# Pacing the per-chunk row gathers that the GpSimd queue issues in `gat_experts`

A Trainium2 kernel in raw Bass, reviewed for correctness before it was run.

## The reference

~~~python
import numpy as np
import jax
import jax.numpy as jnp
def _softmax(x, axis=-1):
    return jax.nn.softmax(x, axis=axis)
def _gelu(x):
    return jax.nn.gelu(x, approximate=True)
def _silu(x):
    return jax.nn.silu(x)
def _sigmoid(x):
    return jax.nn.sigmoid(x)
def _layernorm(x, axis=-1, eps=1e-05):
    m = jnp.mean(x, axis=axis, keepdims=True)
    v = jnp.var(x, axis=axis, keepdims=True)
    return (x - m) / jnp.sqrt(v + eps)
def _scatter_add(tgt, idx, src, axis=0):
    return tgt.at[idx].add(src)
def _segment_sum(src, seg, n):
    return jax.ops.segment_sum(src, seg, n)
kernel_name = 'mk_gps_d1_gnn_r8_853ba5'
def setup_inputs(seed: int=0):
    np.random.seed(seed)
    _w = jnp.asarray
    def _rec_inputs():
        import jax
        import jax.numpy as jnp
        _gk = jax.random.key(seed)
        x = -0.0003713 + 1 * jax.random.normal(jax.random.fold_in(_gk, 1), (12500, 256), jnp.float32)
        src = jax.random.randint(jax.random.fold_in(_gk, 2), (200000,), 0, 12500, jnp.int32)
        dst = jax.random.randint(jax.random.fold_in(_gk, 3), (200000,), 0, 12500, jnp.int32)
        _o = jnp.argsort(dst, stable=True)
        src = src[_o]
        dst = dst[_o]
        return (x, src, dst)
    x, src, dst = _rec_inputs()
    def _L0_gnn_setup():
        import jax, jax.numpy as jnp
        import numpy as np
        N_NODES = 6250
        N_EDGES = 100000
        D_IN = 256
        D_OUT = 256
        BN_EPS = 1e-05
        def _forward(x, edge_index, w1, b1, gamma, beta, w2, b2, w_gcn, b_gcn):
            n = x.shape[0]
            h = x @ w1.T + b1
            mean = jnp.mean(h, axis=0)
            var = jnp.var(h, axis=0)
            h = (h - mean) * jax.lax.rsqrt(var + BN_EPS) * gamma + beta
            h = jax.nn.relu(h)
            h = h @ w2.T + b2
            xw = h @ w_gcn.T
            src = jnp.concatenate([edge_index[0], jnp.arange(n, dtype=edge_index.dtype)])
            dst = jnp.concatenate([edge_index[1], jnp.arange(n, dtype=edge_index.dtype)])
            deg = jax.ops.segment_sum(jnp.ones_like(dst, dtype=xw.dtype), dst, num_segments=n)
            dinv = jnp.where(deg > 0, jax.lax.rsqrt(jnp.maximum(deg, 1.0)), 0.0)
            norm = dinv[src] * dinv[dst]
            msgs = xw[src] * norm[:, None]
            out = jax.ops.segment_sum(msgs, dst, num_segments=n) + b_gcn
            return out
        key = jax.random.key(seed)
        ks = jax.random.split(key, 8)
        x = jax.random.normal(ks[0], (N_NODES, D_IN), dtype=jnp.float32)
        edge_index = jax.random.randint(ks[1], (2, N_EDGES), 0, N_NODES, dtype=jnp.int64)
        s1 = 1.0 / np.sqrt(D_IN)
        s2 = 1.0 / np.sqrt(D_OUT)
        w1 = jax.random.uniform(ks[2], (D_OUT, D_IN), jnp.float32, -s1, s1)
        b1 = jax.random.uniform(ks[3], (D_OUT,), jnp.float32, -s1, s1)
        gamma = jnp.ones((D_OUT,), jnp.float32)
        beta = jnp.zeros((D_OUT,), jnp.float32)
        w2 = jax.random.uniform(ks[4], (D_OUT, D_OUT), jnp.float32, -s2, s2)
        b2 = jax.random.uniform(ks[5], (D_OUT,), jnp.float32, -s2, s2)
        w_gcn = jax.random.uniform(ks[6], (D_OUT, D_OUT), jnp.float32, -s2, s2)
        b_gcn = jnp.zeros((D_OUT,), jnp.float32)
        return {'x': x, 'edge_index': edge_index, 'w1': w1, 'b1': b1, 'gamma': gamma, 'beta': beta, 'w2': w2, 'b2': b2, 'w_gcn': w_gcn, 'b_gcn': b_gcn}
    _L0_gnn_all = _L0_gnn_setup()
    _L0_gnn_in = {k: v for k, v in _L0_gnn_all.items() if k in ('w1', 'b1', 'gamma', 'beta', 'w2', 'b2', 'w_gcn', 'b_gcn')}
    del _L0_gnn_all
    def _L0_mix_setup():
        import jax, jax.numpy as jnp
        import numpy as np
        D_MODEL = 256
        NUM_HEADS = 8
        DEPTH = D_MODEL // NUM_HEADS
        B, L = (32, 512)
        def _feature_map(x):
            return jax.nn.elu(x) + 1.0
        key = jax.random.key(seed)
        ks = jax.random.split(key, 9)
        sc = 1.0 / np.sqrt(D_MODEL)
        return {'x': jax.random.normal(ks[0], (B, L, D_MODEL), dtype=jnp.float32), 'wq': jax.random.normal(ks[1], (D_MODEL, D_MODEL), dtype=jnp.float32) * sc, 'bq': jnp.zeros((D_MODEL,), dtype=jnp.float32), 'wk': jax.random.normal(ks[2], (D_MODEL, D_MODEL), dtype=jnp.float32) * sc, 'bk': jnp.zeros((D_MODEL,), dtype=jnp.float32), 'wv': jax.random.normal(ks[3], (D_MODEL, D_MODEL), dtype=jnp.float32) * sc, 'bv': jnp.zeros((D_MODEL,), dtype=jnp.float32), 'wo': jax.random.normal(ks[4], (D_MODEL, D_MODEL), dtype=jnp.float32) * sc, 'bo': jnp.zeros((D_MODEL,), dtype=jnp.float32)}
    _L0_mix_all = _L0_mix_setup()
    _L0_mix_in = {k: v for k, v in _L0_mix_all.items() if k in ('wq', 'bq', 'wk', 'bk', 'wv', 'bv', 'wo', 'bo')}
    del _L0_mix_all
    def _L0_ffn_setup():
        import jax, jax.numpy as jnp
        import numpy as np
        B, N, D = (16, 512, 256)
        NUM_EXPERTS, TOP_K, HEADS = (4, 2, 4)
        N_EDGES = 131072
        LN_EPS = 1e-05
        def _layernorm(x, g, b):
            mu = x.mean(-1, keepdims=True)
            var = ((x - mu) ** 2).mean(-1, keepdims=True)
            return (x - mu) * jax.lax.rsqrt(var + LN_EPS) * g + b
        def _forward(x, edge_index, W_gat, att_src, att_dst, b_gat, ln_gamma, ln_beta, W1, b1, W2, b2):
            Bc, Nc, Dc = x.shape
            M = Bc * Nc
            x_flat = x.reshape(M, Dc)
            h = (x_flat @ W_gat).reshape(M, HEADS, NUM_EXPERTS)
            loops = jnp.arange(M, dtype=edge_index.dtype)
            src = jnp.concatenate([edge_index[0], loops])
            dst = jnp.concatenate([edge_index[1], loops])
            a_src = (h * att_src).sum(-1)
            a_dst = (h * att_dst).sum(-1)
            e = jax.nn.leaky_relu(a_src[src] + a_dst[dst], negative_slope=0.2)
            e_max = jax.ops.segment_max(e, dst, num_segments=M)
            ee = jnp.exp(e - e_max[dst])
            denom = jax.ops.segment_sum(ee, dst, num_segments=M)
            alpha = ee / (denom[dst] + 1e-16)
            msg = h[src] * alpha[:, :, None]
            agg = jax.ops.segment_sum(msg, dst, num_segments=M).reshape(M, HEADS * NUM_EXPERTS) + b_gat
            scores = _layernorm(agg, ln_gamma, ln_beta).reshape(M, HEADS, NUM_EXPERTS).mean(1)
            scores = scores.reshape(Bc, Nc, NUM_EXPERTS)
            topk_s, topk_i = jax.lax.top_k(scores, TOP_K)
            w = jax.nn.softmax(topk_s, axis=-1)
            out = jnp.zeros_like(x)
            for ei in range(NUM_EXPERTS):
                g = jnp.where(topk_i == ei, w, 0.0).sum(-1)
                hh = jax.nn.gelu(x @ W1[ei] + b1[ei], approximate=False)
                out = out + g[..., None] * (hh @ W2[ei] + b2[ei])
            return out
        key = jax.random.key(seed)
        ks = jax.random.split(key, 8)
        s = 0.05
        return {'x': jax.random.normal(ks[0], (B, N, D), jnp.float32), 'W_gat': jax.random.normal(ks[1], (D, HEADS * NUM_EXPERTS), jnp.float32) * s, 'att_src': jax.random.normal(ks[2], (HEADS, NUM_EXPERTS), jnp.float32) * s, 'att_dst': jax.random.normal(ks[3], (HEADS, NUM_EXPERTS), jnp.float32) * s, 'b_gat': jnp.zeros((HEADS * NUM_EXPERTS,), jnp.float32), 'ln_gamma': jnp.ones((HEADS * NUM_EXPERTS,), jnp.float32), 'ln_beta': jnp.zeros((HEADS * NUM_EXPERTS,), jnp.float32), 'W1': jax.random.normal(ks[4], (NUM_EXPERTS, D, 2 * D), jnp.float32) * s, 'b1': jnp.zeros((NUM_EXPERTS, 2 * D), jnp.float32), 'W2': jax.random.normal(ks[5], (NUM_EXPERTS, 2 * D, D), jnp.float32) * s, 'b2': jnp.zeros((NUM_EXPERTS, D), jnp.float32), 'edge_index': jax.random.randint(ks[6], (2, N_EDGES), 0, B * N, jnp.int32)}
    _L0_ffn_all = _L0_ffn_setup()
    _L0_ffn_in = {k: v for k, v in _L0_ffn_all.items() if k in ('W_gat', 'att_src', 'att_dst', 'b_gat', 'ln_gamma', 'ln_beta', 'W1', 'b1', 'W2', 'b2', 'edge_index')}
    del _L0_ffn_all
    return {'x': x, 'src': src, 'dst': dst, 'L0_gnn_w1': _L0_gnn_in['w1'], 'L0_gnn_b1': _L0_gnn_in['b1'], 'L0_gnn_gamma': _L0_gnn_in['gamma'], 'L0_gnn_beta': _L0_gnn_in['beta'], 'L0_gnn_w2': _L0_gnn_in['w2'], 'L0_gnn_b2': _L0_gnn_in['b2'], 'L0_gnn_w_gcn': _L0_gnn_in['w_gcn'], 'L0_gnn_b_gcn': _L0_gnn_in['b_gcn'], 'L0_mix_wq': _L0_mix_in['wq'], 'L0_mix_bq': _L0_mix_in['bq'], 'L0_mix_wk': _L0_mix_in['wk'], 'L0_mix_bk': _L0_mix_in['bk'], 'L0_mix_wv': _L0_mix_in['wv'], 'L0_mix_bv': _L0_mix_in['bv'], 'L0_mix_wo': _L0_mix_in['wo'], 'L0_mix_bo': _L0_mix_in['bo'], 'L0_ffn_W_gat': _L0_ffn_in['W_gat'], 'L0_ffn_att_src': _L0_ffn_in['att_src'], 'L0_ffn_att_dst': _L0_ffn_in['att_dst'], 'L0_ffn_b_gat': _L0_ffn_in['b_gat'], 'L0_ffn_ln_gamma': _L0_ffn_in['ln_gamma'], 'L0_ffn_ln_beta': _L0_ffn_in['ln_beta'], 'L0_ffn_W1': _L0_ffn_in['W1'], 'L0_ffn_b1': _L0_ffn_in['b1'], 'L0_ffn_W2': _L0_ffn_in['W2'], 'L0_ffn_b2': _L0_ffn_in['b2'], 'L0_ffn_edge_index': _L0_ffn_in['edge_index']}
def reference(x, src, dst, L0_gnn_w1, L0_gnn_b1, L0_gnn_gamma, L0_gnn_beta, L0_gnn_w2, L0_gnn_b2, L0_gnn_w_gcn, L0_gnn_b_gcn, L0_mix_wq, L0_mix_bq, L0_mix_wk, L0_mix_bk, L0_mix_wv, L0_mix_bv, L0_mix_wo, L0_mix_bo, L0_ffn_W_gat, L0_ffn_att_src, L0_ffn_att_dst, L0_ffn_b_gat, L0_ffn_ln_gamma, L0_ffn_ln_beta, L0_ffn_W1, L0_ffn_b1, L0_ffn_W2, L0_ffn_b2, L0_ffn_edge_index):
    import jax
    import jax.numpy as jnp
    def _L0_gnn_ref(x, edge_index, w1, b1, gamma, beta, w2, b2, w_gcn, b_gcn):
        import jax, jax.numpy as jnp
        import numpy as np
        N_NODES = 6250
        N_EDGES = 100000
        D_IN = 256
        D_OUT = 256
        BN_EPS = 1e-05
        def _forward(x, edge_index, w1, b1, gamma, beta, w2, b2, w_gcn, b_gcn):
            n = x.shape[0]
            h = x @ w1.T + b1
            mean = jnp.mean(h, axis=0)
            var = jnp.var(h, axis=0)
            h = (h - mean) * jax.lax.rsqrt(var + BN_EPS) * gamma + beta
            h = jax.nn.relu(h)
            h = h @ w2.T + b2
            xw = h @ w_gcn.T
            src = jnp.concatenate([edge_index[0], jnp.arange(n, dtype=edge_index.dtype)])
            dst = jnp.concatenate([edge_index[1], jnp.arange(n, dtype=edge_index.dtype)])
            deg = jax.ops.segment_sum(jnp.ones_like(dst, dtype=xw.dtype), dst, num_segments=n)
            dinv = jnp.where(deg > 0, jax.lax.rsqrt(jnp.maximum(deg, 1.0)), 0.0)
            norm = dinv[src] * dinv[dst]
            msgs = xw[src] * norm[:, None]
            out = jax.ops.segment_sum(msgs, dst, num_segments=n) + b_gcn
            return out
        return _forward(x, edge_index, w1, b1, gamma, beta, w2, b2, w_gcn, b_gcn)
    def _L0_mix_ref(x, wq, bq, wk, bk, wv, bv, wo, bo):
        import jax, jax.numpy as jnp
        import numpy as np
        D_MODEL = 256
        NUM_HEADS = 8
        DEPTH = D_MODEL // NUM_HEADS
        B, L = (32, 512)
        def _feature_map(x):
            return jax.nn.elu(x) + 1.0
        b, l, _ = x.shape
        q = (x @ wq + bq).reshape(b, l, NUM_HEADS, DEPTH)
        k = (x @ wk + bk).reshape(b, l, NUM_HEADS, DEPTH)
        v = (x @ wv + bv).reshape(b, l, NUM_HEADS, DEPTH)
        q = _feature_map(q)
        k = _feature_map(k)
        kv = jnp.einsum('blhd,blhe->bhde', k, v)
        k_sum = jnp.sum(k, axis=1)
        qkv = jnp.einsum('blhd,bhde->blhe', q, kv)
        normalizer = jnp.einsum('blhd,bhd->blh', q, k_sum) + 1e-06
        out = qkv / normalizer[..., None]
        out = out.reshape(b, l, D_MODEL)
        return out @ wo + bo
    def _L0_ffn_ref(x, W_gat, att_src, att_dst, b_gat, ln_gamma, ln_beta, W1, b1, W2, b2, edge_index):
        import jax, jax.numpy as jnp
        import numpy as np
        B, N, D = (16, 512, 256)
        NUM_EXPERTS, TOP_K, HEADS = (4, 2, 4)
        N_EDGES = 131072
        LN_EPS = 1e-05
        def _layernorm(x, g, b):
            mu = x.mean(-1, keepdims=True)
            var = ((x - mu) ** 2).mean(-1, keepdims=True)
            return (x - mu) * jax.lax.rsqrt(var + LN_EPS) * g + b
        def _forward(x, edge_index, W_gat, att_src, att_dst, b_gat, ln_gamma, ln_beta, W1, b1, W2, b2):
            Bc, Nc, Dc = x.shape
            M = Bc * Nc
            x_flat = x.reshape(M, Dc)
            h = (x_flat @ W_gat).reshape(M, HEADS, NUM_EXPERTS)
            loops = jnp.arange(M, dtype=edge_index.dtype)
            src = jnp.concatenate([edge_index[0], loops])
            dst = jnp.concatenate([edge_index[1], loops])
            a_src = (h * att_src).sum(-1)
            a_dst = (h * att_dst).sum(-1)
            e = jax.nn.leaky_relu(a_src[src] + a_dst[dst], negative_slope=0.2)
            e_max = jax.ops.segment_max(e, dst, num_segments=M)
            ee = jnp.exp(e - e_max[dst])
            denom = jax.ops.segment_sum(ee, dst, num_segments=M)
            alpha = ee / (denom[dst] + 1e-16)
            msg = h[src] * alpha[:, :, None]
            agg = jax.ops.segment_sum(msg, dst, num_segments=M).reshape(M, HEADS * NUM_EXPERTS) + b_gat
            scores = _layernorm(agg, ln_gamma, ln_beta).reshape(M, HEADS, NUM_EXPERTS).mean(1)
            scores = scores.reshape(Bc, Nc, NUM_EXPERTS)
            topk_s, topk_i = jax.lax.top_k(scores, TOP_K)
            w = jax.nn.softmax(topk_s, axis=-1)
            out = jnp.zeros_like(x)
            for ei in range(NUM_EXPERTS):
                g = jnp.where(topk_i == ei, w, 0.0).sum(-1)
                hh = jax.nn.gelu(x @ W1[ei] + b1[ei], approximate=False)
                out = out + g[..., None] * (hh @ W2[ei] + b2[ei])
            return out
        return _forward(x, edge_index, W_gat, att_src, att_dst, b_gat, ln_gamma, ln_beta, W1, b1, W2, b2)
    edge_index = jnp.stack([src, dst])
    xn = _layernorm(x, axis=-1)
    x = x + _L0_gnn_ref(xn, edge_index, L0_gnn_w1, L0_gnn_b1, L0_gnn_gamma, L0_gnn_beta, L0_gnn_w2, L0_gnn_b2, L0_gnn_w_gcn, L0_gnn_b_gcn) + _L0_mix_ref(xn[None], L0_mix_wq, L0_mix_bq, L0_mix_wk, L0_mix_bk, L0_mix_wv, L0_mix_bv, L0_mix_wo, L0_mix_bo)[0]
    x = x + _L0_ffn_ref(_layernorm(x, axis=-1)[None], L0_ffn_W_gat, L0_ffn_att_src, L0_ffn_att_dst, L0_ffn_b_gat, L0_ffn_ln_gamma, L0_ffn_ln_beta, L0_ffn_W1, L0_ffn_b1, L0_ffn_W2, L0_ffn_b2, L0_ffn_edge_index)[0]
    return x
_drawn_inputs = setup_inputs
def setup_inputs(seed=0):
    import zlib
    import numpy as np
    out = dict(_drawn_inputs(seed))
    spreads = {'L0_gnn_gamma': (1.0, 0.2),
     'L0_gnn_beta': (0.0, 0.1),
     'L0_gnn_b_gcn': (0.0, 0.1),
     'L0_mix_bq': (0.0, 2.0),
     'L0_mix_bk': (0.0, 2.0),
     'L0_mix_bv': (0.0, 0.1),
     'L0_mix_bo': (0.0, 0.1),
     'L0_ffn_b_gat': (0.0, 0.1),
     'L0_ffn_ln_gamma': (1.0, 0.2),
     'L0_ffn_ln_beta': (0.0, 0.1),
     'L0_ffn_b1': (0.0, 0.1),
     'L0_ffn_b2': (0.0, 0.1)}
    factors = {'L0_gnn_b1': 64.0, 'L0_mix_wq': 11.285}
    for name, (base, spread) in spreads.items():
        noise = np.random.default_rng([zlib.crc32(name.encode()), seed]).standard_normal(out[name].shape)
        drawn = base * np.exp(spread * noise) if base else spread * noise
        out[name] = jnp.asarray(drawn.astype(out[name].dtype))
    for name, factor in factors.items():
        out[name] = (out[name] * factor).astype(out[name].dtype)
    return out
~~~

## The kernel before

This version passed the check below.

Parts that the change does not touch are left out, as marked.

~~~python
from contextlib import ExitStack, nullcontext
import concourse.bass as bass
from concourse import mybir
F32 = mybir.dt.float32
I32 = mybir.dt.int32
U32 = mybir.dt.uint32
U16 = mybir.dt.uint16
BF16 = mybir.dt.bfloat16
ALU = mybir.AluOpType
ACT = mybir.ActivationFunctionType
AX = mybir.AxisListType
N = 12500
D = 256
P = 128
TN = 125
NT = N // TN
SUB = 4
BN = SUB * TN
NB = N // BN
KC = D // P
HD = 32
EPS = 1e-5
E_GCN, GCN_P = 200000, 125
E_GAT, GAT_P = 131072, 128
GCN_C, GAT_C = E_GCN // GCN_P, E_GAT // GAT_P
BATCH = 8
HALVES = 2
ROUND = BATCH * HALVES
# ... lines 29 to 31 left out
UNIT_GCN = 1
S_GCN = steps_for(E_GCN, UNIT_GCN)
G_GCN = -(-S_GCN // P)
NE, FF = 4, 512
MC = FF // P
GH = 4
BIG = 1e30
GW = GH * NE
ROW = GW + GH
TROW = ROW + GH
TWIDE = 128
SELF = 1 << 14
HALF = E_GAT // P
GC = -(-(E_GAT + N) // P)
LIST = P * GC
LOW, TOP = 10, 17
EARLY = 21
HEAD = 2
# ... lines 50 to 55 left out
class Mem:
# ... lines 57 to 59 left out
    def clear(self):
# ... lines 61 to 67 left out
        for s in self.sems:
            self.nc.release_semaphore(s)
    def sb(self, name, shape, dt=F32):
        return self.ctx.enter_context(self.nc.sbuf_tensor(name, shape, dt))
    def ps(self, name, shape, dt=F32):
        return self.ctx.enter_context(self.nc.psum_tensor(name, shape, dt))
    def sem(self, name):
        self.sems.append(self.nc.alloc_semaphore(name))
        return self.sems[-1]
    def gather_sem(self, name):
        self.kept.append(self.nc.alloc_semaphore(name))
        return self.kept[-1]
    def dram(self, name, shape, dt=F32):
        return self.nc.dram_tensor(name, shape, dt).ap()
# ... lines 82 to 302 left out
def first_half(nc, K, A):
    HB = 16
# ... lines 305 to 307 left out
    with ExitStack() as ctx:
# ... lines 309 to 342 left out
        with nc.Block() as block:
# ... lines 344 to 369 left out
            def _(pe):
                def degrees(r):
                    pe.wait_ge(node_s, r + 1)
                    pe.wait_ge(tile_s, r + 1)
                    for b in range(HB):
                        mm = pe.matmul(pdeg[0:NT, 0, q], ot[0:c, r % 2, b], on[0:c, r % 2, :, b], start=r == 0 and b == 0,
                                       stop=r == rounds - 1 and b == HB - 1)
                    mm.then_inc(used, 1)
                def turn(k):
# ... lines 379 to 511 left out
def table_rows(nc, K, A):
    with ExitStack() as ctx:
# ... lines 514 to 524 left out
        G = G_GCN
# ... lines 526 to 544 left out
        TABLE = 16 + G
# ... lines 546 to 688 left out
HIST = MIX2 + NB * W2 + 10
SLOTS = S_GCN // 2
def gather_mix(nc, K, A):
    RING, HB = 4, 16
    with ExitStack() as ctx:
# ... lines 694 to 697 left out
        hot_s, mm_s, add_s = (m.sem("g_" + s) for s in ("hot", "mm", "add"))
        got = [m.gather_sem(f"g_got{h}") for h in range(RING)]
        area = m.sb("m_area", [P, 9148])
        def part(at, size, shape=None, **kw):
# ... lines 702 to 748 left out
        X = [K.so_x[:, b] for b in range(2)]
# ... lines 750 to 770 left out
        with nc.Block() as block:
            @block.gpsimd
            def _(pool):
                pool.iota(loops, [[-1, HALF]], base=E_GAT - 1, channel_multiplier=-HALF).then_inc(made, 1)
                pool.iota(odd[:], [[1, 1]], base=0, channel_multiplier=1).then_inc(made, 1)
                for g in range(S_GCN // 4):
                    if g >= RING:
                        pool.wait_ge(mm_s, 2 * (g - RING + 1))
                    for j in range(4):
                        pool.indirect_dma_start(out=rows[:, g % RING, j], out_offset=None, in_=K.table,
                                                in_offset=bass.IndirectOffsetOnAxis(
                                                    ap=K.gcn_srcT[:, 4 * g + j:4 * g + j + 1], axis=0)
                                                ).then_inc(got[g % RING], 16)
            @block.sync
            def _(sp):
# ... lines 786 to 834 left out
            def _(pe):
                def gathered(p):
                    g, j = divmod(p, 2)
                    if j == 0:
                        pe.wait_ge(hot_s, g + 1)
                        pe.wait_ge(got[g % RING], 64 * (g // RING + 1))
                    if p >= 4:
                        pe.wait_ge(add_s, 2 * p - 6)
# ... lines 843 to 864 left out
                def accumulate(k, j):
# ... lines 866 to 870 left out
                    for c in range(KC):
                        mm = pe.matmul(pc[:, c * (P + 1):(c + 1) * (P + 1)], ke[q, j % 2, c * P:(c + 1) * P], ve[q, j % 2, c],
                                       start=n == 0 and c == 0, stop=n == NT - 1 and c == KC - 1, skip_group_check=True)
                    mm.then_inc(acc_s, 1)
                def middle(i):
# ... lines 876 to 919 left out
                def degrees(i):
# ... lines 921 to 924 left out
                    for b in range(b0, b0 + 4):
                        mm = pe.matmul(pa[0:NT, q], ot[:, r % 2, b], on[:, r % 2, :, b], start=r == 0 and b == 0,
                                       stop=r == half - 1 and b == HB - 1)
                    if b0 + 4 == HB:
                        mm.then_inc(used, 1)
# ... lines 930 to 996 left out
            def _(act):
                def q_parts(k, o):
                    n = k * KC + o
                    act.wait_ge(q_s, n + 1)
                    if k == 0 and o == 0:
                        act.wait_ge(one_s, 2)
                    act.wait_ge(qf_s, max(n - 1, 0))
# ... lines 1004 to 1072 left out
                for p in range(SLOTS):
# ... lines 1074 to 1079 left out
                    k, r = divmod(p - MIX2, W2)
                    if 0 <= k < NB and r == 2:
                        second(k)
                    if p % 2 == 0:
                        next(order, None)
            @block.vector
            def _(dve):
# ... lines 1087 to 1093 left out
                def tiles_of(g):
                    _, four = nc.values_load_multi_w_load_instructions(
                        K.gcn_tiles[0:1, 4 * g:4 * g + 4], [mybir.EngineType.DVE], min_val=0, max_val=NT - 1,
                        skip_runtime_bounds_check_because="written above as min(count, NT - 1), and a count is not negative")
                    return four
                def add(p, tiles):
# ... lines 1100 to 1184 left out
                def sorter():
# ... lines 1186 to 1216 left out
                    for k in range(1, TOP + 1):
# ... lines 1218 to 1233 left out
                        for j in range(min(k, LOW) - 1, -1, -1):
                            compare(X[b], X[1 - b], 1 << j, HALF)
                            b = 1 - b
                            if j == 0 and k < LOW - 1:
                                negate(X[b], 4 << k, slice(1 << k, 3 << k))
                            if j == 0 and k == LOW - 1:
                                dve.wait_ge(v, n[0])
                                for u in range(2):
# ... lines 1242 to 1262 left out
                    for j in range(LOW - 1, -1, -1):
                        compare(X[b], X[1 - b], 1 << j, 2 * HALF)
                        b = 1 - b
                        yield
                    assert b == sorted_out and n[0] == merge0 + 36
                def lists():
                    nb = [0]
# ... lines 1270 to 1307 left out
                for p in range(SLOTS):
# ... lines 1309 to 1326 left out
                    if p % 2 == 0:
                        next(order, None)
                    if p >= HIST - 40 and p % 2 == 1:
                        next(after, None)
                dve.wait_ge(used, half)
# ... lines 1332 to 1349 left out
def second_norm(nc, K, A):
    with ExitStack() as ctx:
        m = Mem(nc, ctx)
        wg = m.sb("wg", [P, KC, GW])
        att = m.sb("att", [P, 2, GW])
        pre = m.sb("c_pre", [P, 2, SUB, D])
        x1 = m.sb("c_x1", [P, 2, SUB, D])
        xf = m.sb("c_xf", [P, 2, SUB, D])
        xfT = m.sb("c_xfT", [P, 2, KC, BN])
        st6 = m.sb("c_st6", [P, SUB, 6])
        mv = m.sb("c_mv", [P, 2, SUB, 2])
        rs = m.sb("c_rs", [P, 2, SUB, 2])
        hg = m.sb("c_hg", [P, NT, GW])
        prod = m.sb("c_prod", [P, NT, GW])
        trow = m.sb("c_trow", [P, NT, TROW])
        ptr = m.ps("c_ptr", [P, 2, KC, 512])
        ph = m.ps("c_ph", [P, 2, 512])
        S = {n: m.sem("c_" + n) for n in (
            "w", "x1", "st", "mv", "eps", "root", "rec", "xf", "turned", "xfT", "h", "h_sb", "prod", "row", "trow", "out", "pass")}
        l_in = [m.sem(f"c_in{s}") for s in range(2)]
        x1_s = [m.sem(f"c_x1s{s}") for s in range(2)]
        xf_s = [m.sem(f"c_xfs{s}") for s in range(2)]
        with nc.Block() as block:
            @block.sync
            def _(sp):
                sp.dma_start(wg[:], A.W_gat.rearrange("(c p) o -> p c o", p=P)).then_inc(S["w"], 16)
                for n, a in enumerate((A.att_src, A.att_dst)):
                    sp.dma_start(att[:, n], a.rearrange("(o h) e -> o (h e)", o=1).to_broadcast([P, GW])
                                 ).then_inc(S["w"], 16)
                def load(k, i, s):
                    sp.wait_ge(S["x1"], k * SUB + SUB)
                    for p0, p1 in ((0, 120), (120, TN)):
                        sp.dma_start(pre[p0:p1, s], K.pre_d[bass.ds(k, 1)].rearrange("a p j f -> p (a j) f")[p0:p1]
                                     ).then_inc(l_in[s], 16)
                def store(k, i, s):
                    sp.wait_ge(S["x1"], k * SUB + 3 * SUB)
                    for p0, p1 in ((0, 120), (120, TN)):
                        sp.dma_start(K.x1_d[bass.ds(k, 1)].rearrange("a p j f -> p (a j) f")[p0:p1], x1[p0:p1, s]
                                     ).then_inc(x1_s[s], 16)
                    sp.wait_ge(S["xfT"], k * KC + KC)
                    sp.dma_start(K.xfT_d[bass.ds(k, 1)].rearrange("a p c n -> p (a c) n"), xfT[:, s]
                                 ).then_inc(xf_s[s], 16)
                load(0, 0, 0)
                load(1, 0, 1)
                with sp.Fori(0, (NB - 3) // 2) as i:
                    for s in range(2):
                        load(i * 2 + 2 + s, i + 1, s)
                        store(i * 2 + s, i, s)
                load(NB - 1, 0, 0)
                store(NB - 3, 0, 0)
                store(NB - 2, 0, 1)
                store(NB - 1, 0, 0)
                for s in range(2):
                    sp.wait_ge(x1_s[s], 32 * ((NB + 1 - s) // 2))
                    sp.wait_ge(xf_s[s], 16 * ((NB + 1 - s) // 2))
                sp.wait_ge(S["trow"], 1)
                sp.dma_start(K.gtab.rearrange("(t p) f -> p t f", p=TN)[:, :, 0:TROW], trow[0:TN]).then_inc(S["out"], 16)
                sp.wait_ge(S["out"], 16)
            @block.vector
            def _(dve):
                dve.sem_inc(S["x1"], 2 * SUB)
                dve.wait_ge(S["w"], 16 * 3)
                def statistics(k, i, s):
                    dve.wait_ge(l_in[s], i * 32 + 32)
                    dve.wait_ge(x1_s[s], i * 32)
                    for j in range(SUB):
                        t = k * SUB + j
                        dve.scalar_tensor_tensor(x1[0:TN, s, j], K.acc[0:TN, bass.ds(t, 1), :].rearrange("p a f -> p (a f)"),
                                                 K.dinv[0:TN, bass.ds(t, 1)], pre[0:TN, s, j], ALU.mult, ALU.add
                                                 ).then_inc(S["x1"], 1)
                    dve.wait_ge(S["x1"], k * SUB + 3 * SUB)
                    for j in range(SUB):
                        dve.bn_stats(st6[0:TN, j], x1[0:TN, s, j]).then_inc(S["st"], 1)
                    dve.wait_ge(S["st"], k * SUB + SUB)
                    dve.sem_inc(S["pass"], 1)
                    for j in range(SUB):
                        dve.bn_aggr(mv[0:TN, s, j], st6[0:TN, j]).then_inc(S["mv"], 1)
                    dve.wait_ge(S["mv"], k * SUB + SUB)
                    dve.tensor_scalar(rs[0:TN, s, :, 0], mv[0:TN, s, :, 1], EPS, None, ALU.add).then_inc(S["eps"], 1)
                def normalise(k, i, s):
                    dve.wait_ge(S["root"], k + 1)
                    dve.reciprocal(rs[0:TN, s, :, 0], rs[0:TN, s, :, 1]).then_inc(S["rec"], 1)
                    dve.wait_ge(S["rec"], k + 1)
                    dve.wait_ge(S["turned"], i * (2 * KC))
                    for j in range(SUB):
                        dve.tensor_scalar(xf[0:TN, s, j], x1[0:TN, s, j], mv[0:TN, s, j, 0:1], rs[0:TN, s, j, 0:1],
                                          ALU.subtract, ALU.mult).then_inc(S["xf"], 1)
                    dve.wait_ge(S["xf"], k * SUB + SUB)
                statistics(0, 0, 0)
                with dve.Fori(0, NB // 2) as i:
                    statistics(i * 2 + 1, i, 1)
                    normalise(i * 2, i, 0)
                    statistics(i * 2 + 2, i + 1, 0)
                    normalise(i * 2 + 1, i, 1)
                normalise(NB - 1, NB // 2, 0)
                dve.wait_ge(S["h_sb"], NB)
                v4 = "p t (h e) -> p t h e"
                n = 0
                shape = [TN, NT, GW]
                dve.tensor_copy(trow[0:TN, :, 0:GW], hg[0:TN]).then_inc(S["row"], 1)
                for a, out in ((0, trow[0:TN, :, GW:ROW]), (1, trow[0:TN, :, ROW:TROW])):
                    dve.tensor_tensor(prod[0:TN], hg[0:TN], att[0:TN, a].unsqueeze(1).to_broadcast(shape), ALU.mult
                                      ).then_inc(S["prod"], 1)
                    dve.wait_ge(S["prod"], a + 1)
                    dve.tensor_reduce(out, prod[0:TN].rearrange(v4, h=GH), AX.X, ALU.add).then_inc(S["row"], 1)
                    dve.wait_ge(S["row"], a + 2)
                dve.sem_inc(S["trow"], 1)
            @block.scalar
            def _(act):
                def roots(k, s):
                    act.wait_ge(S["eps"], k + 1)
                    act.activation(rs[0:TN, s, :, 1], rs[0:TN, s, :, 0], ACT.Sqrt).then_inc(S["root"], 1)
                def body(k, i, s):
                    if not (isinstance(k, int) and k == NB - 1):
                        roots(k + 1, 1 - s)
                    act.wait_ge(xf_s[s], i * 16)
                    for c in range(KC):
                        act.wait_ge(S["turned"], k * KC + c + 1)
                        act.copy(xfT[:, s, c], ptr[:, s, c, 0:BN]).then_inc(S["xfT"], 1)
                    act.wait_ge(S["h"], k + 1)
                    act.copy(hg[0:TN, bass.ds(k * SUB, SUB), :], ph[0:TN, s, 0:SUB * GW].rearrange("p (j o) -> p j o", j=SUB)
                             ).then_inc(S["h_sb"], 1)
                roots(0, 0)
                blocks(act, body)
            @block.tensor
            def _(pe):
                pe.wait_ge(S["w"], 16 * 3)
                def body(k, i, s):
                    pe.wait_ge(S["xf"], k * SUB + SUB)
                    pe.wait_ge(S["xfT"], i * (2 * KC))
                    for c in range(KC):
                        for j in range(SUB):
                            mm = pe.transpose(ptr[:, s, c, j * TN:(j + 1) * TN], xf[0:TN, s, j, c * P:(c + 1) * P],
                                              K.ident[0:TN, 0:TN])
                        mm.then_inc(S["turned"], 1)
                    pe.wait_ge(S["xfT"], k * KC + KC)
                    pe.wait_ge(S["h_sb"], i * 2)
                    for j in range(SUB):
                        for c in range(KC):
                            mm = pe.matmul(ph[0:TN, s, j * GW:(j + 1) * GW], xfT[:, s, c, j * TN:(j + 1) * TN], wg[:, c],
                                           start=c == 0, stop=c == KC - 1, skip_group_check=True)
                    mm.then_inc(S["h"], 1)
                blocks(pe, body)
class Expert:
    def __init__(self, m):
        self.w1 = m.sb("f_w1", [P, NE, KC, FF])
        self.w2 = m.sb("f_w2", [P, NE, MC, D])
        self.b1 = m.sb("f_b1", [P, NE, MC])
        self.b2 = m.sb("f_b2", [P, NE, D])
        self.xfT = m.sb("f_xfT", [P, 2, KC, BN])
        self.hh = m.sb("f_hh", [P, 2, MC, BN])
    def up(self, pe, ph, s, e, o):
        for c in range(KC):
            mm = pe.matmul(ph[:, o, 0:BN], self.w1[:, e, c, o * P:(o + 1) * P], self.xfT[:, s, c],
                           start=c == 0, stop=c == KC - 1)
        return mm
    def down(self, pe, py, e, j):
        for c in range(MC):
            mm = pe.matmul(py[0:TN, e % 2, j // 2, (j % 2) * D:(j % 2 + 1) * D], self.hh[:, e % 2, c, j * TN:(j + 1) * TN],
                           self.w2[:, e, c], start=c == 0, stop=c == MC - 1, skip_group_check=True)
        return mm
def gat_experts(nc, K, A):
    W = 34
    chunks = GC // W
    units = EARLY * NE
    at_unit = [4 + 31 * c // 10 for c in range(chunks) if 5 + 31 * c // 10 < units]
    with ExitStack() as ctx:
        m = Mem(nc, ctx)
        X = K.expert
        rows = m.sb("n_rows", [P, 3, W, TWIDE])
        first = m.sb("n_first", [P, TWIDE])
        zero = m.sb("n_zero", [P, TROW])
        am = m.sb("n_am", [P, GH, W])
        ad = m.sb("n_ad", [P, 2, GH, W])
        e_ = m.sb("n_e", [P, GH, W])
        mx = m.sb("n_mx", [P, 2, GH, W + 1])
        wf = m.sb("n_wf", [P, 2, GH, W])
        x = m.sb("n_x", [P, GW, W])
        o_ = m.sb("n_o", [P, 2, W, TROW])
        x1 = m.sb("p_x1", [P, 2, SUB, D])
        xb = m.sb("p_xb", [P, SUB, D])
        ob = m.sb("p_ob", [P, 2, SUB, NE, D])
        ph = m.ps("p_ph", [P, MC, 512])
        py = m.ps("p_py", [P, 2, 2, 512])
        head_s, v, exp_s, max_s, eaten, zeroed = (m.sem("n_" + s) for s in ("head", "v", "exp", "max", "eaten", "zeroed"))
        w_s, up_s, hh_s, down_s, xb_s, ob_s = (m.sem("p_" + s) for s in ("w", "up", "hh", "down", "xb", "ob"))
        got = [m.gather_sem(f"n_got{s}") for s in range(3)]
        stored = [m.sem(f"n_stored{s}") for s in range(2)]
        in_x = [m.sem(f"p_in_x{s}") for s in range(2)]
        in_1 = [m.sem(f"p_in_1{s}") for s in range(2)]
        kept = [m.sem(f"p_kept{s}") for s in range(2)]
        TO_EXP, ALL = 15, 36
        OBS = NE * 2
        with nc.Block() as block:
            @block.gpsimd
            def _(pool):
                pool.indirect_dma_start(out=first[:], out_offset=None, in_=K.gtab,
                                        in_offset=bass.IndirectOffsetOnAxis(ap=K.gat_head[:, 0:1], axis=0)
                                        ).then_inc(head_s, 16)
                for c in range(chunks):
                    if c >= 3:
                        pool.wait_ge(eaten, c - 2)
                    for j in range(W):
                        pool.indirect_dma_start(out=rows[:, c % 3, j], out_offset=None, in_=K.gtab,
                                                in_offset=bass.IndirectOffsetOnAxis(
                                                    ap=K.gat_src[:, c * W + j:c * W + j + 1], axis=0)
                                                ).then_inc(got[c % 3], 16)
            @block.sync
            def _(sp):
                def load(k):
                    s = k % 2
                    if k >= 2:
                        sp.wait_ge(up_s, (k - 1) * NE * MC)
                    sp.dma_start(X.xfT[:, s], K.xfT_d[k].rearrange("p c n -> p c n")).then_inc(in_x[s], 16)
                    if k >= 2:
                        sp.wait_ge(xb_s, (k - 1) * NE)
                    rows_in_two(sp, x1[:, s], K.x1_d[k], in_1[s])
                def keep(c):
                    sp.wait_ge(v, (c + 1) * ALL)
                    sp.wait_ge(max_s, c + 1)
                    sp.dma_start(K.gout[0:LIST].rearrange("(p c) f -> p c f", p=P)[:, c * W:(c + 1) * W], o_[:, c % 2]
                                 ).then_inc(stored[c % 2], 16)
                for e in range(NE):
                    sp.dma_start(X.w1[:, e], A.W1[e].rearrange("(c p) o -> p c o", p=P)).then_inc(w_s, 16)
                    sp.dma_start(X.w2[:, e], A.W2[e].rearrange("(c p) o -> p c o", p=P)).then_inc(w_s, 16)
                    sp.dma_start(X.b2[:, e], A.b2f[e:e + 1].to_broadcast([P, D])).then_inc(w_s, 16)
                    with nc.allow_non_contiguous_dma(reason="biases"):
                        sp.dma_start(X.b1[:, e], A.b1f[e].rearrange("(c p) -> p c", p=P)).then_inc(w_s, 16)
                load(0)
                load(1)
                sp.wait_ge(zeroed, 1)
                sp.dma_start(K.gout[LIST:LIST + P], zero[:]).then_inc(zeroed, 16)
                for u in range(units):
                    if u - 1 in at_unit:
                        keep(at_unit.index(u - 1))
                    k, e = divmod(u, NE)
                    if e == NE - 1:
                        if k + 2 < EARLY:
                            load(k + 2)
                        sp.wait_ge(ob_s, (k + 1) * OBS)
                        rows_in_two(sp, K.o_d[k], ob[:, k % 2], kept[k % 2])
                for c in range(len(at_unit), chunks):
                    keep(c)
                for s in range(2):
                    sp.wait_ge(stored[s], 16 * ((chunks + 1 - s) // 2))
                    sp.wait_ge(kept[s], 32 * ((EARLY + 1 - s) // 2))
                sp.wait_ge(zeroed, 17)
            @block.tensor
            def _(pe):
                pe.wait_ge(w_s, 64 * NE)
                def up(k, e):
                    for o in range(MC):
                        n = k * (NE * MC) + e * MC + o
                        if n >= MC:
                            pe.wait_ge(hh_s, n - MC + 1)
                        X.up(pe, ph, k % 2, e, o).then_inc(up_s, 1)
                def down(k, e):
                    pe.wait_ge(hh_s, k * (NE * MC) + (e + 1) * MC)
                    if k or e >= 2:
                        pe.wait_ge(ob_s, k * OBS + (e - 1) * 2)
                    for j in range(SUB):
                        X.down(pe, py, e, j).then_inc(down_s, 1)
                for k in range(EARLY):
                    pe.wait_ge(in_x[k % 2], 16 * (k // 2 + 1))
                    up(k, 0)
                    for e in range(NE):
                        if e + 1 < NE:
                            up(k, e + 1)
                        down(k, e)
            @block.vector
            def _(dve):
                n = [0]
                def step(ins, wait=True):
                    n[0] += 1
                    ins.then_inc(v, 1)
                    if wait:
                        dve.wait_ge(v, n[0])
                def to_exponents(c):
                    s, q, span = c % 3, c % 2, slice(c * W, (c + 1) * W)
                    by_col = rows[:, s].rearrange("p w f -> p f w")
                    opens, cut = (t[:, span].unsqueeze(1).to_broadcast([P, GH, W]) for t in (K.opens, K.cut))
                    if c == 0:
                        step(dve.memset(mx[:, q, :, 0:1], -BIG))
                        dve.wait_ge(head_s, 16)
                    else:
                        step(dve.tensor_copy(mx[:, q, :, 0:1], mx[:, 1 - q, :, W:W + 1]))
                    dve.wait_ge(got[s], 16 * W * (c // 3 + 1))
                    step(dve.tensor_tensor(am[:], by_col[:, ROW:TROW], opens, ALU.mult))
                    for h in range(GH):
                        last = first[:, ROW + h:ROW + h + 1] if c == 0 else ad[:, 1 - q, h, W - 1:W]
                        step(dve.tensor_tensor_scan(ad[:, q, h], K.goes[:, span], am[:, h], last, ALU.mult, ALU.add),
                             wait=h == GH - 1)
                    step(dve.tensor_tensor(e_[:], ad[:, q], by_col[:, GW:ROW], ALU.add))
                    step(dve.scalar_tensor_tensor(e_[:], e_[:], 0.2, e_[:], ALU.mult, ALU.max))
                    dve.wait_ge(max_s, max(c - 1, 0))
                    for h in range(GH):
                        step(dve.tensor_tensor_scan(mx[:, q, h, 1:W + 1], K.cut[:, span], e_[:, h], mx[:, q, h, 0:1],
                                                    ALU.add, ALU.max), wait=h == GH - 1)
                    step(dve.tensor_tensor(wf[:, 0], e_[:], mx[:, q, :, 1:W + 1], ALU.subtract), wait=False)
                    step(dve.tensor_tensor(wf[:, 1], mx[:, q, :, 0:W], cut, ALU.add))
                    step(dve.tensor_tensor(wf[:, 1], wf[:, 1], mx[:, q, :, 1:W + 1], ALU.subtract), wait=False)
                    assert n[0] == c * ALL + TO_EXP
                def sums(c):
                    s, q = c % 3, c % 2
                    by_col = rows[:, s].rearrange("p w f -> p f w")
                    dve.wait_ge(exp_s, c + 1)
                    heads = [P, GH, NE, W]
                    step(dve.tensor_tensor(x[:].rearrange("p (h e) w -> p h e w", h=GH),
                                           by_col[:, 0:GW].rearrange("p (h e) w -> p h e w", h=GH),
                                           wf[:, 0].unsqueeze(2).to_broadcast(heads), ALU.mult))
                    dve.sem_inc(eaten, 1)
                    if c >= 2:
                        dve.wait_ge(stored[q], 16 * (c // 2))
                    for g in range(ROW):
                        h = g // NE if g < GW else g - GW
                        step(dve.tensor_tensor_scan(o_[:, q, :, g], wf[:, 1, h], x[:, g] if g < GW else wf[:, 0, h],
                                                    0.0 if c == 0 else o_[:, 1 - q, W - 1, g:g + 1], ALU.mult, ALU.add),
                             wait=g == ROW - 1)
                    assert n[0] == (c + 1) * ALL
                def take(k, e):
                    s = k % 2
                    if e == 0:
                        dve.wait_ge(in_1[s], 32 * (k // 2 + 1))
                        if k >= 2:
                            dve.wait_ge(kept[s], 32 * (k // 2))
                    if k or e:
                        dve.wait_ge(ob_s, k * OBS + e * 2)
                    dve.tensor_tensor(xb[0:TN], x1[0:TN, s], X.b2[0:TN, e].unsqueeze(1).to_broadcast([TN, SUB, D]), ALU.add
                                      ).then_inc(xb_s, 1)
                    dve.wait_ge(xb_s, k * NE + e + 1)
                    for a in range(2):
                        pair = slice(2 * a, 2 * a + 2)
                        dve.wait_ge(down_s, (k * NE + e) * SUB + 2 * a + 2)
                        dve.tensor_tensor(ob[0:TN, s, pair, e], py[0:TN, e % 2, a].rearrange("p (j f) -> p j f", j=2),
                                          xb[0:TN, pair], ALU.add).then_inc(ob_s, 1)
                dve.memset(zero[:], 0.0).then_inc(zeroed, 1)
                dve.wait_ge(w_s, 64 * NE)
                for u in range(units):
                    take(*divmod(u, NE))
                    if u - 1 in at_unit:
                        sums(at_unit.index(u - 1))
                    if u in at_unit:
                        to_exponents(at_unit.index(u))
                for c in range(len(at_unit), chunks):
                    to_exponents(c)
                    sums(c)
                q = (chunks - 1) % 2
                step(dve.tensor_copy(K.tail[:, 0], o_[:, q, W - 1, 0:ROW]))
                step(dve.tensor_copy(K.tail[:, 1, 0:GW].rearrange("p (h e) -> p h e", h=GH),
                                     mx[:, q, :, W:W + 1].to_broadcast([P, GH, NE])))
                step(dve.tensor_copy(K.tail[:, 1, GW:ROW], mx[:, q, :, W]))
                step(dve.tensor_copy(K.tail[:, 2], K.whole[:].to_broadcast([P, ROW])))
            @block.scalar
            def _(act):
                def gelu(k, e):
                    if k or e >= 2:
                        act.wait_ge(down_s, (k * NE + e - 1) * SUB)
                    for o in range(MC):
                        act.wait_ge(up_s, k * (NE * MC) + e * MC + o + 1)
                        act.activation(X.hh[:, e % 2, o], ph[:, o, 0:BN], ACT.Gelu, bias=X.b1[:, e, o:o + 1]).then_inc(hh_s, 1)
                def chunk(c):
                    act.wait_ge(v, c * ALL + TO_EXP)
                    act.activation(wf[:], wf[:], ACT.Exp).then_inc(exp_s, 1)
                    if c >= 2:
                        act.wait_ge(stored[c % 2], 16 * (c // 2))
                    act.copy(o_[:, c % 2, :, ROW:TROW].rearrange("p w h -> p h w"), mx[:, c % 2, :, 1:W + 1]
                             ).then_inc(max_s, 1)
                act.wait_ge(w_s, 64 * NE)
                for u in range(units):
                    gelu(*divmod(u, NE))
                    if u - 1 in at_unit:
                        chunk(at_unit.index(u - 1))
                for c in range(len(at_unit), chunks):
                    chunk(c)
def gat_finish(nc, K):
    with ExitStack() as ctx:
        m = Mem(nc, ctx)
        ends = m.sb("f_ends", [P, 3, P])
        mx = m.sb("f_mx", [P, P + 1])
        sums = m.sb("f_sums", [P, P + 1])
        wf = m.sb("f_wf", [P, 2, P])
        x = m.sb("f_x", [P, P])
        carry = m.sb("f_carry", [P, 2, ROW])
        row = m.sb("f_row", [P, TROW])
        new = m.sb("f_new", [P, TROW])
        two = m.sb("f_two", [P, 2, GH])
        part = m.sb("f_part", [P, 2, ROW])
        pt = m.ps("f_pt", [P, 3, P])
        pb = m.ps("f_pb", [P, 2, ROW])
        turned, v, exp_s, had, sent = (m.sem("f_" + s) for s in ("turned", "v", "exp", "had", "sent"))
        got = m.gather_sem("f_got")
        r = slice(0, ROW)
        with nc.Block() as block:
            @block.gpsimd
            def _(pool):
                pool.indirect_dma_start(out=row[:], out_offset=None, in_=K.gout,
                                        in_offset=bass.IndirectOffsetOnAxis(ap=K.gat_head[:, 1:2], axis=0)
                                        ).then_inc(had, 16)
                pool.wait_ge(v, 19)
                pool.indirect_dma_start(out=K.gout, out_offset=bass.IndirectOffsetOnAxis(ap=K.gat_head[:, 1:2], axis=0),
                                        in_=new[:], in_offset=None).then_inc(sent, 16)
                pool.wait_ge(sent, 16)
                for t in range(NT):
                    pool.indirect_dma_start(out=K.gsum[:, t], out_offset=None, in_=K.gout,
                                            in_offset=bass.IndirectOffsetOnAxis(ap=K.gat_last[:, t:t + 1], axis=0)
                                            ).then_inc(got, 16)
                pool.wait_ge(got, 16 * NT)
            @block.tensor
            def _(pe):
# ... lines 1759 to 1804 left out
def finale(nc, K, A):
# ... lines 1806 to 1812 left out
    RING = 3
    with ExitStack() as ctx:
        m = Mem(nc, ctx)
        X = K.expert
# ... lines 1817 to 1838 left out
        NY, NO = NE * SUB * 2, (NE - 1) * SUB
# ... lines 1840 to 2076 left out
_ARGS = {
# ... lines 2078 to 2085 left out
_TURNED = {"L0_gnn_w1": "w1T", "L0_gnn_w_gcn": "wgT"}
def kernel(**inputs):
# ... lines 2088 to 2093 left out
    A = types.SimpleNamespace()
# ... lines 2095 to 2097 left out
    for name, a in given:
        arrays[f"in_{name}"] = a
        A.__dict__[name] = nc.dram_tensor(f"in_{name}", a.shape, _mybir.dt.from_np(a.dtype), kind="ExternalInput").ap()
    A.out = nc.dram_tensor("out_x", (N, D), _mybir.dt.float32, kind="ExternalOutput").ap()
# ... lines 2102 to 2105 left out
~~~

## The change

The GpSimd program of `gat_experts` issues 34 indirect gathers per chunk back to back, each fetching 128 rows of the attention table into one of three ring slots of `rows`. The change keeps that queue from running far ahead. From the seventeenth gather of a chunk on, at every eighth gather, the issuer waits on the slot's own semaphore until all but the last eight gathers issued so far are counted. At most 16 gathers of a chunk are then outstanding, which bounds the descriptors queued, and the consumers' waits stay as they were.

~~~diff
--- before.py
+++ after.py
@@ -1549,8 +1549,10 @@
                 for c in range(chunks):
                     if c >= 3:
                         pool.wait_ge(eaten, c - 2)
                     for j in range(W):
+                        if j > 8 and j % 8 == 0:
+                            pool.wait_ge(got[c % 3], 16 * W * (c // 3) + 16 * (j - 8))
                         pool.indirect_dma_start(out=rows[:, c % 3, j], out_offset=None, in_=K.gtab,
                                                 in_offset=bass.IndirectOffsetOnAxis(
                                                     ap=K.gat_src[:, c * W + j:c * W + j + 1], axis=0)
                                                 ).then_inc(got[c % 3], 16)
~~~

## The check

The check is the build for the chip, then a run in the instruction-level simulator with its race detector on. The run must end, and the outputs must be finite and agree with the reference within bounds. The ways it can end:

A. it passes
B. a data race: two accesses to the same memory (SBUF, PSUM or DRAM) that nothing orders, a PSUM bank conflict among them
C. a semaphore race: a wait that different increments can meet, or an increment or clear that is not ordered with a wait and can change what the wait sees
D. deadlock or hang: instructions wait on each other for ever, whether the build finds the cycle, the simulator stops, or the run times out
E. NaN or inf turns up in an output or on the way
F. wrong values: finite, but they differ from the reference by more than the check allows
G. a read of memory that was never written or still holds another tile's data, or an access out of bounds
H. the build refuses the kernel: no space, an operand or instruction that the hardware rules do not allow, or a check of the builder such as low-precision accumulation
I. the chip stops the program with an error

## The review, before the run

**What changed.** Only GpSimd's issue loop changed. It gains waits on `got[c % 3]` at j = 16, 24 and 32. No address, shape or increment moves.

**Counts.** GC = ceil((131072 + 12500) / 128) = 1122 and W = 34, so there are 33 chunks, 11 per slot. Every gather adds 16. When chunk c starts, its slot semaphore has been promised 16·34·(c//3), which is the base in the new wait. At j = 16 the target is base + 128 with 256 issued. At j = 24 it is base + 256 with 384 issued. At j = 32 it is base + 384 with 512 issued. Every target is below what has been issued, so each wait can be met.

**Deadlock.** The gathers depend only on `eaten`, which is waited on before the inner loop. They finish without any later GpSimd instruction. DVE still waits for the full `16 * W * (c // 3 + 1)`, which arrives once j = 33 has been issued and landed. No cycle appears.

**Slot reuse.** For c >= 3, `pool.wait_ge(eaten, c - 2)` holds chunk c until DVE has reached `dve.sem_inc(eaten, 1)` in `sums(c - 3)`. That follows `dve.wait_ge(got[s], ...)` at the full count, and the last read of `rows` is waited on through `step` before `dve.sem_inc(eaten, 1)`. So the base is settled: every older increment on this semaphore has arrived before the first gather of chunk c.

**Data.** `rows[:, c % 3, j]` has distinct bytes per j and is read only after the full count. The new waits only add ordering, so no data race, unwritten read or change of values follows from them.

**Meaning of the new waits.** This is the least trusted place. Before the change, each wait on a gather semaphore asked for everything issued on it: `16 * W * (c // 3 + 1)` here, `64 * (g // RING + 1)` in `gather_mix`, `16 * NT` in `gat_finish`. One semaphore per ring slot keeps those totals exact.

The new line asks for a part. At c = 0, j = 16, sixteen gathers, 0 to 15, are in flight on `got[0]`, and they may contribute 256 in total. The wait wants 128. Gathers 0 to 7 can supply that, but so can 8 to 15, or eight units from each of the sixteen.

The Trainium skill's page "DMA: Bandwidth & Descriptors" says that a transfer's 16 arrives as separate increments from independently finishing engines. It adds that two in-flight transfers sharing a semaphore can satisfy a wait meant for the first. It also says that issuing from the same queue does not order completions.

Nothing in the code orders gather j's increments against gather j + 8's. At j = 24 and j = 32 the earlier partial wait does not help, since it did not establish which gathers had finished.

The wait is meant only as a throttle, and no consumer relies on which gathers landed. The result would be right under any completion order. A race detector that follows semaphores does not know this intent: it sees a threshold that different increments can meet. The alternative is that it treats the SWDGE queue as completing in order, in which case the prefix is unique and the version passes. No visible line shows such a partial wait over DMA increments being accepted.

**Other engines.** PE, ACT and SP do not touch `got`. `first` uses its own `head_s`. PSUM tiles `ph` and `py` are untouched.

**Repair.** Give the throttle groups their own semaphores, each waited on only at the total issued on it. Alternatively, issue a smaller group and wait for its full count before issuing the next.

Chances: A 0.26, B 0.02, C 0.67, D 0.02, E 0.005, F 0.01, G 0.005, H 0.01, I 0.00.

Forecast: C.

## The result

The version failed with a semaphore race.

~~~text
SemaphoreRace: Pool (I-39752) waits for semaphore $249 n_got0 >= 128, which can be met by Pool (I-39704) (incremented it to 16), Pool (I-39707) (incremented it to 32), Pool (I-39710) (incremented it to 48), Pool (I-39713) (incremented it to 64), Pool (I-39716) (incremented it to 80), Pool (I-39719) (incremented it to 96), Pool (I-39722) (incremented it to 112), Pool (I-39725) (incremented it to 128) and also by Pool (I-39728) (incremented it to 144), Pool (I-39731) (incremented it to 160), Pool (I-39734) (incremented it to 176), Pool (I-39737) (incremented it to 192), Pool (I-39740) (incremented it to 208), Pool (I-39743) (incremented it to 224), Pool (I-39746) (incremented it to 240), Pool (I-39749) (incremented it to 256): on hardware the wait may pass after either.
~~~

## The repair

A later version passed the same check. Against the failing version:

~~~diff
--- before.py
+++ after.py
@@ -1505,18 +1505,20 @@
         return mm
     def down(self, pe, py, e, j):
         for c in range(MC):
             mm = pe.matmul(py[0:TN, e % 2, j // 2, (j % 2) * D:(j % 2 + 1) * D], self.hh[:, e % 2, c, j * TN:(j + 1) * TN],
                            self.w2[:, e, c], start=c == 0, stop=c == MC - 1, skip_group_check=True)
         return mm
 def gat_experts(nc, K, A):
     W = 34
     chunks = GC // W
+    PARTS = (9, 9, 8, 8)
+    assert sum(PARTS) == W
     units = EARLY * NE
     at_unit = [4 + 31 * c // 10 for c in range(chunks) if 5 + 31 * c // 10 < units]
     with ExitStack() as ctx:
         m = Mem(nc, ctx)
         X = K.expert
         rows = m.sb("n_rows", [P, 3, W, TWIDE])
         first = m.sb("n_first", [P, TWIDE])
         zero = m.sb("n_zero", [P, TROW])
         am = m.sb("n_am", [P, GH, W])
@@ -1527,41 +1529,45 @@
         x = m.sb("n_x", [P, GW, W])
         o_ = m.sb("n_o", [P, 2, W, TROW])
         x1 = m.sb("p_x1", [P, 2, SUB, D])
         xb = m.sb("p_xb", [P, SUB, D])
         ob = m.sb("p_ob", [P, 2, SUB, NE, D])
         ph = m.ps("p_ph", [P, MC, 512])
         py = m.ps("p_py", [P, 2, 2, 512])
         head_s, v, exp_s, max_s, eaten, zeroed = (m.sem("n_" + s) for s in ("head", "v", "exp", "max", "eaten", "zeroed"))
         w_s, up_s, hh_s, down_s, xb_s, ob_s = (m.sem("p_" + s) for s in ("w", "up", "hh", "down", "xb", "ob"))
-        got = [m.gather_sem(f"n_got{s}") for s in range(3)]
+        got = [[m.gather_sem(f"n_got{s}_{b}") for b in range(len(PARTS))] for s in range(3)]
         stored = [m.sem(f"n_stored{s}") for s in range(2)]
         in_x = [m.sem(f"p_in_x{s}") for s in range(2)]
         in_1 = [m.sem(f"p_in_1{s}") for s in range(2)]
         kept = [m.sem(f"p_kept{s}") for s in range(2)]
         TO_EXP, ALL = 15, 36
         OBS = NE * 2
         with nc.Block() as block:
             @block.gpsimd
             def _(pool):
                 pool.indirect_dma_start(out=first[:], out_offset=None, in_=K.gtab,
                                         in_offset=bass.IndirectOffsetOnAxis(ap=K.gat_head[:, 0:1], axis=0)
                                         ).then_inc(head_s, 16)
                 for c in range(chunks):
                     if c >= 3:
                         pool.wait_ge(eaten, c - 2)
-                    for j in range(W):
-                        if j > 8 and j % 8 == 0:
-                            pool.wait_ge(got[c % 3], 16 * W * (c // 3) + 16 * (j - 8))
-                        pool.indirect_dma_start(out=rows[:, c % 3, j], out_offset=None, in_=K.gtab,
-                                                in_offset=bass.IndirectOffsetOnAxis(
-                                                    ap=K.gat_src[:, c * W + j:c * W + j + 1], axis=0)
-                                                ).then_inc(got[c % 3], 16)
+                    j = 0
+                    for b, size in enumerate(PARTS):
+                        c0, b0 = (c, b - 2) if b >= 2 else (c - 1, b - 2 + len(PARTS))
+                        if c0 >= 0:
+                            pool.wait_ge(got[c0 % 3][b0], 16 * PARTS[b0] * (c0 // 3 + 1))
+                        for _ in range(size):
+                            pool.indirect_dma_start(out=rows[:, c % 3, j], out_offset=None, in_=K.gtab,
+                                                    in_offset=bass.IndirectOffsetOnAxis(
+                                                        ap=K.gat_src[:, c * W + j:c * W + j + 1], axis=0)
+                                                    ).then_inc(got[c % 3][b], 16)
+                            j += 1
             @block.sync
             def _(sp):
                 def load(k):
                     s = k % 2
                     if k >= 2:
                         sp.wait_ge(up_s, (k - 1) * NE * MC)
                     sp.dma_start(X.xfT[:, s], K.xfT_d[k].rearrange("p c n -> p c n")).then_inc(in_x[s], 16)
                     if k >= 2:
                         sp.wait_ge(xb_s, (k - 1) * NE)
@@ -1629,19 +1635,20 @@
                 def to_exponents(c):
                     s, q, span = c % 3, c % 2, slice(c * W, (c + 1) * W)
                     by_col = rows[:, s].rearrange("p w f -> p f w")
                     opens, cut = (t[:, span].unsqueeze(1).to_broadcast([P, GH, W]) for t in (K.opens, K.cut))
                     if c == 0:
                         step(dve.memset(mx[:, q, :, 0:1], -BIG))
                         dve.wait_ge(head_s, 16)
                     else:
                         step(dve.tensor_copy(mx[:, q, :, 0:1], mx[:, 1 - q, :, W:W + 1]))
-                    dve.wait_ge(got[s], 16 * W * (c // 3 + 1))
+                    for b, size in enumerate(PARTS):
+                        dve.wait_ge(got[s][b], 16 * size * (c // 3 + 1))
                     step(dve.tensor_tensor(am[:], by_col[:, ROW:TROW], opens, ALU.mult))
                     for h in range(GH):
                         last = first[:, ROW + h:ROW + h + 1] if c == 0 else ad[:, 1 - q, h, W - 1:W]
                         step(dve.tensor_tensor_scan(ad[:, q, h], K.goes[:, span], am[:, h], last, ALU.mult, ALU.add),
                              wait=h == GH - 1)
                     step(dve.tensor_tensor(e_[:], ad[:, q], by_col[:, GW:ROW], ALU.add))
                     step(dve.scalar_tensor_tensor(e_[:], e_[:], 0.2, e_[:], ALU.mult, ALU.max))
                     dve.wait_ge(max_s, max(c - 1, 0))
                     for h in range(GH):
~~~

## Which parts matter

Each of these was run through the same check:

- only the part of the repair at lines 1514 to 1514 (from `units = EARLY * NE`) of the failing version: failed with a semaphore race, as before
- the repair without its part at lines 1536 to 1536 (from `got = [m.gather_sem(f"n_got{s}") for s in range(3)]`) of the failing version: was refused by the build ("AssertionError: assertion failed: bass.cur_block.is_none() /   line 2111, in kernel: program(nc, A) /   line 2029, in program: with ExitStack() as ctx:")
- the repair without its part at lines 1552 to 1558 (from `for j in range(W):`) of the failing version: was refused by the build ("AssertionError: assertion failed: bass.cur_block.is_none() /   line 2107, in kernel: program(nc, A) /   line 2025, in program: with ExitStack() as ctx:")
- the repair without its part at lines 1638 to 1638 (from `dve.wait_ge(got[s], 16 * W * (c // 3 + 1))`) of the failing version: was refused by the build ("AssertionError: assertion failed: bass.cur_block.is_none() /   line 2110, in kernel: program(nc, A) /   line 2028, in program: with ExitStack() as ctx:")

## Why

**The fault.** It lies in the two added lines:

`if j > 8 and j % 8 == 0:`
`pool.wait_ge(got[c % 3], 16 * W * (c // 3) + 16 * (j - 8))`

All 34 gathers of a chunk increment one semaphore, `got[c % 3]`, by 16 each. The new wait asks for less than has already been issued on that semaphore.

The tool names `n_got0 >= 128`. The target 16·34·(c//3) + 16·(j − 8) equals 128 on slot 0 only at c = 0, j = 16. There j = 24 asks for 256 and j = 32 for 384, and the next chunk on slot 0, c = 3, starts at 544 + 128 = 672.

At c = 0, j = 16, gathers 0 to 15 have been issued and may add 256 in all. The message splits them as the code does: eight increments counted to 128, which the wait means, and eight more counted to 256. Nothing between gather 0 and gather 15 waits for any of them. The second eight can therefore supply counts that the wait takes for the first eight. The version before the change had no such wait and passed, so these two lines bring the race in.

**What the repair does.** It gives each ring slot four semaphores, one per group of 9, 9, 8 and 8 gathers. Before a group, GpSimd waits for the group two earlier: `pool.wait_ge(got[c0 % 3][b0], 16 * PARTS[b0] * (c0 // 3 + 1))`.

That target is everything issued on that semaphore so far. The next increments on it come from chunk c0 + 3, whose gathers are issued later. Older increments were all waited for, by DVE before `sem_inc(eaten, 1)`. No other increments can meet the wait. This cures the fault and does not merely silence the check: the pacing stays, with at most two groups, up to 18 gathers, outstanding, and each wait now proves that one named group has landed.

**Which parts carry it.**
- `PARTS` and its `assert` alone: the race remained, since nothing used them yet.
- The repair without the new `got` list, without the issue loop, or without the DVE wait loop: the build refused each one with `assertion failed: bass.cur_block.is_none()`. The message names no operand. The likely reason is that one side treats `got[s]` as a list of semaphores and the other as a single semaphore; that is an inference.

So these three parts go together, and the runs do not measure them against the race one by one. By the arithmetic, the per-group semaphores and the waits at their full totals remove it. The old DVE wait was not at fault, as it asked for the full count. It changes only because the count is now split in four.

**Not settled.** The tool reported one wait. Whether it would also have objected at j = 24, at j = 32 or on slots 1 and 2 was not run, though the form is the same. Other group sizes were not run. Whether pacing was needed on a chip is not shown.

## On a chip

The early pass can happen on a chip: the Trainium skill's page "DMA: Bandwidth & Descriptors" says that the engines of a transfer count separately and that two transfers in flight on one semaphore can fill a wait meant for the first. By the code shown no data would be wrong, because DVE still waits for the full `16 * W * (c // 3 + 1)` before it reads `rows`; the early wait would fail to prove that the gathers it was meant for had finished, so the bound of 16 outstanding gathers would not be guaranteed. No chip run is shown.

## The review in hindsight

The forecast was right, and the review named the very wait that the tool reported. The deciding step was to set the target against what had been issued: "At c = 0, j = 16, sixteen gathers, 0 to 15, are in flight on `got[0]`, and they may contribute 256 in total. The wait wants 128." Comparing this with the three gather waits that the review quotes, each of which asks for the full total, showed that the new line was of another kind.

The review had shown that every wait could be met and that no consumer depended on the order, and it did not let that stand for safety. It kept 0.26 for a pass in case the queue counts as completing in order. The run settles that: the detector does not take the increments of these gathers, issued on one GpSimd queue with no wait between them, as ordered for this wait.

The remark that the earlier partial wait does not help at j = 24 and j = 32 was not tested, since the tool printed only the first wait. The first repair that the review proposed, separate semaphores waited on at their totals, is the form of the version that passed.

## What to carry to other kernels

When a change adds a wait on a DMA semaphore, compare its target with everything that may have been issued on that semaphore, by any engine, before the wait passes. If the target is smaller and nothing else orders the transfers, later ones can meet it, even when all come from one queue and even when the wait is only a throttle. Give each group of transfers that is waited for on its own its own semaphore, wait for the group's full total, and check that nothing further is issued on that semaphore before that wait has passed.
